# A change to a kernel

A Trainium2 kernel in raw Bass. Each change is traced through the code before it is run; then its result is given, and at the end why.

## The kernel

This version passes the check below. Parts that the changes do not touch are left out, as marked.

~~~python
import concourse.bass as bass
from concourse import mybir
from contextlib import ExitStack
NODES, EDGES, D, DE, DG = 6250, 100000, 256, 64, 128
P = 125
T, ET = NODES // P, EDGES // P
GT = 2
G, N = T // GT, GT * P
EB = 10
B = ET // EB
K = 5
HID0, HID1, HID2 = 512, 512, 1024
E, CAP = 8, 977
# ... lines 14 to 16 left out
CB = (4, 12, 8, 8, 8, 20, 8, 8, 4)
CFIRST = tuple(sum(CB[:c]) for c in range(len(CB)))
CLAST = tuple(CFIRST[c] + CB[c] - 1 for c in range(len(CB)))
GA = 14
BR = 128
TB = -(-NODES // BR)
CG = tuple(-(-((EB * P * n + TB * (BR - 1)) // BR) // GA) for n in CB)
GFIRST = tuple(sum(CG[:c]) for c in range(len(CB)))
NGA = sum(CG)
CW = DE + 1
RW = CW + 2
PB = 7
ND = 5
DB = CFIRST[ND]
CAPS = (2, 3, 2, 2, 2)
RANGES = ((288, (0, 1), 0), (352, (2,), 0), (464, (3,), 0), (304, (4,), 0), (304, (4,), 304))
SPAN = (288, 288, 352, 464, 608)
FIRST_OF = (0, 0, 2, 3, 4)
NK = 48
KD = GA * sum(CG[:ND]) + max(CAPS)
# ... lines 37 to 44 left out
WN = 96
HB0 = 2 * DB
NHB = 2 * B - HB0
NB = NODES + 128
IW = 128 + E
# ... lines 50 to 53 left out
SW = 100
WIDE_AT = NGA - CG[-1]
# ... lines 56 to 61 left out
ROW_PARTS = (slice(0, 120), slice(120, P))
PW = 16 * len(ROW_PARTS)
CT = ET // G
ZSEM = (0, 1, 2, 2, 3, 3, 4, 4, 4)
HW = EB // 2
# ... lines 67 to 74 stand in the diff
    def __init__(self, sem=None):
        self.sem, self.base, self.k = sem, 0, 0
    def up(self):
        self.k += 1
        return 1
    def value(self):
        return self.base + self.k
def in_turns(eng, steps, body, total, head, tail, unit, first=0):
    per = 0
    for g in range(first, first + head):
        had = steps.value()
        body(g)
        per = steps.value() - had
    start = steps.value()
    with eng.Fori((first + head) // unit, (total - tail) // unit) as i:
        for s in range(unit):
            g = i * unit + s
            steps.base, steps.k = start + (g - first - head) * per, 0
            body(g, s)
            assert steps.k == per
    steps.base, steps.k = start + (total - tail - first - head) * per, 0
# ... lines 96 to 105 stand in the diff
    f32, f32r, bf16, i32, u32 = mybir.dt.float32, mybir.dt.float32r, mybir.dt.bfloat16, mybir.dt.int32, mybir.dt.uint32
    ALU, ACT, AX = mybir.AluOpType, mybir.ActivationFunctionType, mybir.AxisListType.X
    ctx = ExitStack()
    with ctx:
# ... lines 110 to 150 left out
        before = sb("before", [P, P])
        ones_all = sb("ones", [128, P])
        ones = ones_all[0:P, :]
        iota_f = sb("lo_iota", [128, 2 * P])
        lo_iota = iota_f[0:P, :]
# ... lines 156 to 161 left out
        windows = sb("windows", [1, 2 * B])
        met = sb("met", [P, 1])
        in_order = sb("in_order", [1, 1], i32)
        away = sb("away", [P, 2, EB])
        iota_i = sb("iota_i", [128, 2 * P], i32)
        neg_half = sb("neg_half", [P, T])
        stat = sb("stat", [P, 2, GT, 6])
# ... lines 169 to 175 left out
        stat5 = sb("stat5", [P, 5, 6])
        mv5 = sb("mv5", [P, 5, 2])
        mv1 = sb("mv1", [P, T, 2])
        rstd1 = sb("rstd1", [P, T])
# ... lines 180 to 182 left out
        dis = sb("dis", [P, T])
# ... lines 184 to 199 left out
        gw = sb("gw", [128, 2, E])
        gb = sb("gb", [P, E])
        b1E = sb("b1E", [128, 2, 8])
        b2E = sb("b2E", [P, 2, D])
        ps = ctx.enter_context(nc.psum_tensor("ps", [128, 8, 512], f32))
# ... lines 205 to 208 left out
        S, o = cut(big, P, o, 2 * EB * P)
# ... lines 210 to 212 left out
        S = S.rearrange("p (s t q) -> p s t q", s=2, t=EB)
# ... lines 214 to 224 left out
        bk_ge, o = cut(ends, TB, o, GA * max(CG))
# ... lines 226 to 293 left out
        accT = big[:, 0:2 * NB].rearrange("p (c n) -> p c n", c=2)
# ... lines 295 to 321 left out
        row3 = xg_area[:, 16 * T:(16 + XW - D) * T].rearrange("p (t c) -> p t c", t=T)
# ... lines 323 to 334 left out
        acc_gate = wk_area[0:P, 0:2 * T * E].rearrange("p (t c e) -> p t c e", t=T, c=2)
        x_gate = yb[:, :, :, :].rearrange("p s t d -> p (s t d)")[:, 0:T * E]
        x_now = xh[:, 0, 0, :]
        xT1 = ends[:, KEPT:KEPT + 2 * P].rearrange("p (c n) -> p c n", c=2)
        id_gw = hT_flat[:, 3608:3608 + 2 * IW].rearrange("p (c n) -> p c n", c=2)
        tile_end, gate_sum = g50[:, 14, 0:E], g50[:, 15, 0:E]
# ... lines 341 to 356 left out
        logit3, sum3, mean3, hot3 = (r.rearrange("p (t e) -> p t e", t=T) for r in (logit, sum_part, mean_part, expert_hot))
# ... lines 358 to 384 left out
        x3_v = x3_rows.rearrange("(t p) d -> p t d", p=P)
        s_dve, s_pool = sem("dve_steps"), sem("pool_steps")
# ... lines 387 to 389 left out
        s_hist, s_histp, s_pos, s_words = sem("bucket_args"), sem("bucket_products"), sem("positions_set"), sem("place_words_set")
# ... lines 391 to 406 left out
        s_router, s_rprod, s_e1, s_e1x = sem("router_mean_ids_rows"), sem("router_products"), sem("router_args"), sem("softmax_exps")
# ... lines 408 to 415 left out
        s_onto, s_offs, s_gk, s_pair, s_acc = sem("window_select_set"), sem("window_offsets_set"), [sem(f"half_block_gathered{i}") for i in range(4)], sem("window_sums_in_psum"), sem("window_sums_added")
        s_idx = sem("step_indices_set")
        s_dvf, s_branch, s_fzd, s_fs = sem("dve_steps_unsorted"), sem("branch_zeros_set"), sem("node_tables_zeroed"), sem("node_tables_summed")
        s_drow = [sem(f"dst_rows_then_tables_in{i}") for i in range(2)]
        s_mt = [sem(f"msg_scattered{k}") for k in range(K)]
        s_v3, s_r3, s_t3, s_t3e, s_l3 = sem("ln3_var"), sem("ln3_rstd"), sem("x_T_in_psum"), sem("x_T_in_sbuf"), sem("gate_parts_set")
        s_gate, s_grk = sem("gate_args_probs_onehot_slots"), sem("gate_ranks_then_tokens_in_psum")
        s_rows, s_prob = [sem(f"x3_rows_written{i}") for i in range(2)], sem("probabilities_written")
# ... lines 424 to 435 left out
        s_accT, ACCT = s_cmm, G
        s_upd, UPD = s_h0, 4 * G
        s_hplo, HPLO = s_h1, 2 * G
        s_endk, ENDK = s_raw, 32
        s_tabs, TABS = s_t1, G
        s_lnb, LNB = s_v0, 1
        s_z, Z1 = s_csel, G
        s_yr, YR = s_hist, 3 * len(CB)
# ... lines 444 to 450 stand in the diff
        QN = E * ST // GT
        QE = ST // GT
        HALF = (2, 3, 6, 7)
        HALF0 = (2, 3, 6, 1)
        def chunk_of(b):
            return max(c for c in range(len(CB)) if CFIRST[c] <= b)
# ... lines 457 to 462 left out
        def _(sp):
# ... lines 464 to 528 left out
            def store_h(g, s=None):
                last = isinstance(g, int) and g == G - 1
# ... lines 531 to 540 left out
                for p in ROW_PARTS:
                    sp.dma_start(h_v[p, bass.ds(g * GT, GT), :], row_[p]).then_inc(s_hlast[0] if last else s_hw[0], 16)
                for p in ROW_PARTS:
                    sp.dma_start(hp_v[p, bass.ds(g * GT, GT), :], part_[p, :, :, :].bitcast(f32).rearrange("p t k d -> p t (k d)")).then_inc(s_hlast[1] if last else s_hw[1], 16)
            in_turns(sp, steps, store_h, G, 2, 3, 2)
            sp.wait_ge(s_hw[1], PW * (G - 1))
            def load_h(r, h, q, i, slot):
# ... lines 548 to 559 stand in the diff
                    turns(sp, r, h_turn)
            def load_dst(b, s=None):
                s = b % 2 if s is None else s
# ... lines 563 to 568 left out
            def load_tables(g, s=None):
                s = g % 2 if s is None else s
                if not (isinstance(g, int) and g < 2):
# ... lines 572 to 586 stand in the diff
                sp.wait_ge(s_upd, UPD + g + 1)
                for p in ROW_PARTS:
                    sp.dma_start(x3_v[p, n, 0:D], x[p, n, :]).then_inc(s_rows[s], 16)
# ... lines 590 to 602 stand in the diff
            sp.wait_ge(s_gate, 3)
            with nc.allow_non_contiguous_dma(reason="three columns of the experts' rows"):
                for p in ROW_PARTS:
                    sp.dma_start(x3_v[p, :, D:XW], row3[p]).then_inc(s_prob, 16)
            for i in range(2):
                sp.wait_ge(s_rows[i], PW * ((G + 1 - i) // 2))
# ... lines 609 to 621 left out
        def _(act):
# ... lines 623 to 778 left out
            def h_copy(g, s):
                last = isinstance(g, int) and g == G - 1
# ... lines 781 to 845 left out
            def select_nodes(hb, slot):
                if not (isinstance(hb, int) and hb < 4):
                    act.wait_ge(s_pair, hb - 3)
                for i in range(HW):
                    i_ = act.activation(onto[:, slot, i, :], lo_iota[:, 0:WN], ACT.Abs, bias=not_dst[:, bass.ds((HB0 + hb) * HW + i, 1)])
# ... lines 851 to 853 left out
            def adjacency_copy(r, q, i):
                w, s = RANGES[r][0], q % 2
                act.wait_ge(s_adj, ADJ + q + 12 * i + 1)
# ... lines 857 to 865 stand in the diff
                i_ = act.activation(xT1, ps[:, 7, 0:2 * P].rearrange("p (c n) -> p c n", c=2), ACT.Copy)
# ... lines 867 to 877 stand in the diff
                            gate_tile(w)
                    elif r == 3 and isinstance(w, int) and w == T:
                        last_gate_tile()
                    hb = r * 16 + i * 4 + m + 2
                    if not (isinstance(hb, int) and hb + 1 >= NHB):
                        sources(hb + 1, (m + 3) % 4, r * 4 + i + (m + 3) // 4)
                    if not (isinstance(hb, int) and hb >= NHB):
# ... lines 885 to 893 left out
            def msg_copy(b, s=None):
                s = b % 2 if s is None else s
                act.wait_ge(s_mmm, b + 1)
                if not (isinstance(b, int) and b < 2):
# ... lines 898 to 907 stand in the diff
                act.activation(xTg[:, s], ps[:, 2 + s, 0:2 * N].rearrange("p (c n) -> p c n", c=2), ACT.Copy).then_inc(s_t3e, 1)
            act.wait_ge(s_sched, 1)
            act.wait_ge(s_back, SPARE + 64)
# ... lines 911 to 919 stand in the diff
                for k in range(K):
                    for c in range(8):
                        act.dma_start(node_sum[k].rearrange("(p t) d -> p (t d)", p=P)[:, c * 1632:(c + 1) * 1632], z2[:, 0:1632]).then_inc(s_fzd, 16)
                in_turns(act, steps, msg_copy, B, 2, 2, 2)
                act.wait_ge(s_fzd, 16 * 8 * K)
                in_turns(act, Steps(), gate_copy, G, 4, 3, 2)
                act.activation(gate_sum, ps[0:P, 5, 0:E], ACT.Copy).then_inc(s_t3e, 1)
# ... lines 927 to 955 left out
            def expert(e, es=None):
                last = isinstance(e, int) and e == E - 1
# ... lines 958 to 978 left out
        def _(pool):
# ... lines 980 to 1013 left out
            def root(ready, done, n, out_, in_):
                pool.wait_ge(ready, n)
                nc.gpsimd.tensor_tensor(out_, in_, neg_half[:, 0:in_.shape[1]], ALU.pow).then_inc(done, 1)
# ... lines 1017 to 1078 left out
            def messages(b, s=None):
# ... lines 1080 to 1083 left out
                for i in range(EB):
                    k = i % K
                    if not (isinstance(b, int) and b == 0 and i < K):
                        pool.wait_ge(s_mt[k], b * (16 * EB // K) + 16 * (i // K))
# ... lines 1088 to 1124 stand in the diff
                gather(0, 0)
                in_turns(pool, steps, messages, B, 2, 2, 2)
                root(s_v3, s_r3, 1, row3[:, :, 1:2].rearrange("p t a -> p (t a)"), rstd1[:, :])
            for c in range(T // EB):
# ... lines 1129 to 1131 left out
                nc.gpsimd.tensor_tensor(token_parts[:, c % 2, :, 0, :], hi_hot[:, c % 2],
                                        hi_iota[:, c * EB:(c + 1) * EB].unsqueeze(2).to_broadcast([P, EB, E * ST]), ALU.mult).then_inc(s_tp[1], 1)
# ... lines 1134 to 1179 left out
        def _(dve):
            v = nc.vector
            st = Steps(s_dve)
            unsorted = Steps(s_dvf)
            def settle(c=st):
                dve.wait_ge(c.sem, c.value())
# ... lines 1186 to 1291 left out
            def x_stats(b, s=None, c=st):
                tiles = b * 5
# ... lines 1294 to 1315 left out
            for c in range(ND):
                b_ = EB * CFIRST[FIRST_OF[c]]
                v.tensor_scalar(windows[:, 2 * CFIRST[c]:2 * (CLAST[c] + 1)], dst_f[0:1, b_:b_ + 1].to_broadcast([1, 2 * CB[c]]),
                                float(NB - SPAN[c]), None, ALU.min).then_inc(s_dve, st.up())
            v.tensor_copy(windows[:, HB0:2 * B], dst_f[0:1, HB0 * HW:ET].rearrange("a (b k) -> a b k", k=HW)[:, :, 0:1].rearrange("a b k -> a (b k)")).then_inc(s_sch, 1)
            v.tensor_scalar(bk_ge[0:1, 0:ND * TB], btab[0:1, 0:ND * TB], float(min(CAPS)), None, ALU.is_gt).then_inc(s_dve, st.up())
            settle()
# ... lines 1323 to 1328 stand in the diff
            v.tensor_tensor(not_dst.rearrange("p (b k) -> p b k", k=HW), ps[0:P, 3, 0:2 * B].unsqueeze(2).to_broadcast([P, 2 * B, HW]),
                            dst_f.rearrange("p (b k) -> p b k", k=HW), ALU.subtract).then_inc(s_dve, st.up())
            settle()
            v.tensor_scalar(hits[0], not_dst, 0.0, None, ALU.is_le).then_inc(s_dve, st.up())
            settle()
            for first, last, span in [(CFIRST[c], CLAST[c] + 1, SPAN[c]) for c in range(ND)] + [(DB, B, WN)]:
                n = slice(first * EB, last * EB)
                v.scalar_tensor_tensor(hits[1][:, n], not_dst[:, n], -float(span), hits[0][:, n], ALU.is_gt, ALU.mult).then_inc(s_dve, st.up())
            settle()
            v.tensor_reduce(met[:, :], hits[1], AX, ALU.add).then_inc(s_sch, 1)
# ... lines 1339 to 1526 left out
            def ffn0(g, s=None):
                fixed = isinstance(g, int)
                s = g % 2 if s is None else s
                xs = x[:, bass.ds(g * GT, GT), :]
# ... lines 1531 to 1571 left out
            def add_window(hb, s):
                word = dve.value_load(at_words[0:1, bass.ds(hb, 1)], min_val=0, max_val=NODES)
                word = nc.s_assert_within(word, 0, NODES, skip_runtime_bounds_check_because="a window starts at a node")
                rows = accT[:, :, bass.ds(word, WN)]
# ... lines 1576 to 1579 left out
            def add_range(r):
# ... lines 1581 to 1585 left out
                for c in range(2):
                    rows = accT[:, c, bass.ds(word, w)]
# ... lines 1588 to 1590 left out
            def select_edges(r, h, q, i):
                w, n = RANGES[r][0], STEP_TILES[r]
                s = q % 2
                if not (isinstance(i, int) and q + 12 * i < 2):
                    dve.wait_ge(s_adj, ADJ + q + 12 * i - 1)
                v.tensor_tensor(node_sel[:, s, 0:n, :], near[:, 0:BR].unsqueeze(1).to_broadcast([BR, n, BR]),
# ... lines 1597 to 1606 stand in the diff
            sorted_ = Steps(s_tabs)
            sorted_.base = TABS
            def in_order_sums():
                v.tensor_copy(near[:, 0:2 * P], iota_f[:, :]).then_inc(s_tabs, sorted_.up())
                v.tensor_scalar(near[:, 2 * P:4 * P], iota_f[:, :], 2.0 * P, None, ALU.add).then_inc(s_tabs, sorted_.up())
                for c in range(2):
                    v.tensor_copy(id_gw[:, c, 0:128], ident[:, :]).then_inc(s_tabs, sorted_.up())
                    v.tensor_copy(id_gw[:, c, 128:IW], gw[:, c, :]).then_inc(s_tabs, sorted_.up())
                v.tensor_copy(at_words, windows[0:1, HB0:2 * B]).then_inc(s_tabs, sorted_.up())
# ... lines 1616 to 1626 left out
                for k, (r, c) in enumerate(MADD):
                    o_ = sum(CAPS[j] for j in RANGES[r][1] if j < c)
                    n = STEP_TILES[r]
                    v.tensor_tensor(dst_rel[:, REL_AT[r]:REL_AT[r] + TB * n].rearrange("p (h k) -> p h k", h=TB)[:, :, o_:o_ + CAPS[c]],
                                    kept_dst[:, KEPT_AT[r]:KEPT_AT[r] + TB * n].rearrange("p (h k) -> p h k", h=TB)[:, :, o_:o_ + CAPS[c]],
                                    to_rel[k], ALU.add).then_inc(s_tabs, sorted_.up())
                settle(sorted_)
                for r in range(len(RANGES)):
                    select_edges(r, 0, r * TB, 0)
# ... lines 1636 to 1664 stand in the diff
                    xs = x[:, n, :].rearrange("p a d -> p (a d)")
                    i_ = v.scalar_tensor_tensor(xs, acc[:, n, :].rearrange("p a d -> p (a d)"), dis[:, n], xs, ALU.mult, ALU.add)
                i_.then_inc(s_upd, 1)
            def msg_select(b, s, turn):
                c = unsorted
                dve.wait_ge(s_drow[s], turn * 16)
# ... lines 1671 to 1679 left out
            def sum_tables(g, s, turn):
                c = unsorted
                dve.wait_ge(s_drow[s], turn * (16 * K) + 16 * (B // 2))
                for k in range(1, K):
                    o_ = acc[:, bass.ds(g * GT, GT), :] if k == K - 1 else yb[:, s]
# ... lines 1685 to 1688 left out
            def gate_constants(c):
# ... lines 1690 to 1693 left out
                v.tensor_copy(hi_keys, lo_iota[:, 1:1 + E * ST]).then_inc(c.sem, c.up())
                v.tensor_scalar(lo_keys, lo_iota[:, 0:128], -float(P), None, ALU.add).then_inc(c.sem, c.up())
                v.tensor_scalar(left, e_iota[:, :], -1.0, float(E), ALU.mult, ALU.add).then_inc(c.sem, c.up())
                v.tensor_scalar(one_up, n_iota[:, 0:1], 1.0, None, ALU.add).then_inc(c.sem, c.up())
# ... lines 1698 to 1732 stand in the diff
                by_turns(msg_select, (0, B), unsorted)
                by_turns(sum_tables, (0, G - 1), unsorted)
                sum_tables(G - 1, 0, G // 2 + 1)
                dve.wait_ge(s_fs, G)
                in_turns(dve, Steps(), add_rows, G, 2, 1, 2)
                dve.wait_ge(s_upd, UPD + G)
                in_turns(dve, unsorted, x3_stats, T // 5, 2, 0, 2)
                v.memset(acc_gate, 0.0).then_inc(unsorted.sem, unsorted.up())
                dve.wait_ge(s_l3, G)
                v.tensor_copy(x_gate, ps[0:P, 6, 0:T * E]).then_inc(unsorted.sem, unsorted.up())
# ... lines 1743 to 1749 stand in the diff
            def ts(o_, i0, c1, c2, op0, op1=ALU.bypass):
                v.tensor_scalar(o_, i0, c1, c2, op0, op1).then_inc(s_dve, st.up())
                settle()
            def red(o_, i_, op):
                v.tensor_reduce(o_, i_, AX, op).then_inc(s_dve, st.up())
# ... lines 1755 to 1824 left out
            def expert_out(e, es=None):
                fixed = isinstance(e, int)
                es = e % 2 if es is None else es
                for j in range(QE):
# ... lines 1829 to 1831 left out
                    last = fixed and e == E - 1
# ... lines 1833 to 1879 left out
        def _(pe):
# ... lines 1881 to 2050 left out
            def hidden0(g, s):
                pe.wait_ge(s_xlo, g + 1)
                for i in range(4):
                    if not (isinstance(g, int) and g == 0):
                        pe.wait_ge(s_hBe, g * 4 + (i - 3))
                    for m in (2 * i, 2 * i + 1):
                        f = slice(m * 128, (m + 1) * 128)
                        o_ = ps[:, HALF0[i], m % 2 * N:(m % 2 + 1) * N]
# ... lines 2059 to 2063 left out
            def ffn0(g, s=None):
# ... lines 2065 to 2076 left out
                for t in range(GT):
                    rows, o_ = slice(t * P, (t + 1) * P), ps[0:P, 4 + s, t * D:(t + 1) * D]
# ... lines 2079 to 2119 left out
            def gate_tile(w):
                fixed = isinstance(w, int)
                pe.wait_ge(s_t3e, w + 1)
                if not (fixed and w == 0):
                    for c in range(2):
                        i_ = mm(ps[0:P, 7, 2 * P:2 * P + E], xT1[:, c, :], gw[:, c, :], start=(c == 0), stop=(c == 1))
                if not (fixed and w == T):
# ... lines 2127 to 2145 stand in the diff
                    if r:
# ... lines 2147 to 2159 stand in the diff
                    pe.wait_ge(s_gk[2 * s + j], turns * (16 * HW))
                if not first:
                    pe.wait_ge(s_mcp, b)
# ... lines 2163 to 2165 left out
            def T3(g, s):
                pe.wait_ge(s_upd, UPD + g + 1)
# ... lines 2168 to 2173 left out
            def gate_mm(g):
# ... lines 2175 to 2177 left out
                pe.wait_ge(s_t3e, g + 1)
                for t in range(GT):
                    for c in range(2):
                        i_ = mm(ps[0:P, 6, (g * GT + t) * E:(g * GT + t + 1) * E], xTg[:, s, c, t * P:(t + 1) * P], gw[:, c, :], start=(c == 0), stop=(c == 1))
# ... lines 2182 to 2193 stand in the diff
                with pe.Fori(1, B // 2) as i:
# ... lines 2195 to 2201 stand in the diff
            pe.wait_ge(s_gate, 2)
            mm(ps[0:P, 3, 0:T * E], ones_b, expert_hot, start=True, stop=True)
            mm(ps[0:P, 2, 0:T * E], before_b, expert_hot, start=True, stop=True).then_inc(s_grk, 1)
# ... lines 2205 to 2220 left out
            def hidden5(q, s, es):
                pe.wait_ge(s_t5lo, q + 1)
                for i in range(4):
                    if not (isinstance(q, int) and q == 0):
                        pe.wait_ge(s_h5e, q * 4 + (i - 3))
                    for m in (2 * i, 2 * i + 1):
                        f = slice(m * 128, (m + 1) * 128)
                        for c in range(2):
                            o_ = ps[:, HALF[i], m % 2 * N:(m % 2 + 1) * N]
# ... lines 2230 to 2233 left out
            def out5(q, s, es):
# ... lines 2235 to 2238 left out
                for t in range(GT):
                    rows, o_ = slice(t * P, (t + 1) * P), ps[0:P, 4 + s, t * D:(t + 1) * D]
# ... lines 2241 to 2245 left out
            def expert(e, es=None):
                last = isinstance(e, int) and e == E - 1
# ... lines 2248 to 2281 left out
~~~

## The check

Each version is built for the chip and then run in the instruction-level simulator with its race detector on. The run must end, and the outputs must be finite and agree with the reference within bounds. A version can fail by a data race, a semaphore race, a deadlock, NaN or inf, wrong values, a read of memory that it has not written, or a refusal by the build. The simulator fills memory that was never written with NaN and refuses most reads of bytes that still belong to an earlier tile.

## Change 1, to the kernel above

~~~diff
--- before.py
+++ after.py
@@ -67,8 +67,16 @@
 MEAN, RSTD, PROB = range(D, D + 3)
 XW = D + 3
 EPS = 1e-5
-GATE_BATCHES = ((0, 6), (6, 12), (12, 18), (18, 23))
-GATE_LAST = GATE_BATCHES[-1][1] * GT
+MIDDLE = {h: h - 64 if h < 74 else h - 32 for h in range(64, 78)}
+BEHIND = {h: h - 38 for h in range(52, 80)}
+TURN_OF = {}
+for h in range(52, 80):
+    for tile in ([MIDDLE[h]] if h in MIDDLE else []) + [BEHIND[h]]:
+        TURN_OF[tile] = (len(TURN_OF), h // 4)
+EARLY = len(TURN_OF)
+LATE_SUMS = (5, 6, 23, 24)
+EARLY_TILES = (slice(14, 46), slice(0, 10))
+LATE_TILES = (slice(10, 14), slice(46, 50))
 OUT_COPIES = 5
 FMAX = 3.4028234663852886e38
 class Steps:
@@ -96,10 +104,8 @@
     for g in range(total - tail, total):
         body(g)
 def turns(eng, r, turn):
-    turn(r, 0)
-    with eng.Fori(1, 3) as i:
+    for i in range(4):
         turn(r, i)
-    turn(r, 3)
 def uses(g, s, each):
     return g * (each // 2) + (each - s * (each // 2))
 def build(nc, a, out):
@@ -444,7 +450,7 @@
         s_spare, SPARE = s_back, 16
         s_hlast, HLAST = [s_cst, s_wA], [160, 64]
         s_m3, M3 = s_pos, len(CB)
-        s_gl, GL = s_words, len(CB)
+        s_lns, LNS = s_rprod, 2
         s_col64, COL64 = s_deg, 1
         s_wide, WIDE = s_bAset, 1
         s_tp, TP = [s_bA, s_bAset], [1, WIDE + CG[-1]]
@@ -548,12 +554,23 @@
                 if not (isinstance(i, int) and q + 12 * i < 3):
                     sp.wait_ge(s_prod, PROD + q + 12 * i - 2)
                 sp.dma_start(h_in_r[:, slot].bitcast(f32).rearrange("p k d -> p (k d)"), h_parts.rearrange("(b p) d -> b p d", p=BR)[bass.ds(h, 1)].rearrange("a p d -> p (a d)")).then_inc(s_hin[slot], 16)
+            def store_group(g, rows):
+                n = slice(g * GT, (g + 1) * GT)
+                sp.wait_ge(s_upd, UPD + (EARLY + LATE_SUMS.index(g) if g in LATE_SUMS else max(TURN_OF[k][0] for k in range(g * GT, (g + 1) * GT))) + 1)
+                for p in ROW_PARTS:
+                    sp.dma_start(x3_v[p, n, 0:D], x[p, n, :]).then_inc(rows, 16)
+            def store_turn(turn):
+                for g in range(G):
+                    if g not in LATE_SUMS and max(TURN_OF[k][1] for k in range(g * GT, (g + 1) * GT)) == turn:
+                        store_group(g, s_rows[7 <= g < 19])
             def h_turn(r, i):
                 if isinstance(i, int) and (r, i) == (0, 3):
                     sp.wait_ge(s_hlast[1], HLAST[1] + PW)
                 for k in range(12):
                     q = r * TB + k + 1
                     load_h(r, i * 12 + k + 1, q, i, q % 3)
+                    if k == 5:
+                        store_turn(r * 4 + i - 1)
             def load_parts():
                 for r in range(len(RANGES)):
                     load_h(r, 0, r * TB, 0, r * TB % 3)
@@ -572,15 +589,6 @@
                     sp.wait_ge(s_fs, g - 1)
                 for k in range(K):
                     sp.dma_start(tab[:, s, k], ns_v[k][:, bass.ds(g * GT, GT), :]).then_inc(s_drow[s], 16)
-            with sp.If_eq(sp.to_reg(sp.value_load(in_order[0:1, 0:1], min_val=0, max_val=1)), 1):
-                load_parts()
-            with sp.Else():
-                sp.wait_ge(s_hlast[1], HLAST[1] + PW)
-                sp.wait_ge(s_branch, 1)
-                in_turns(sp, steps, load_dst, B, 2, 2, 2)
-                for k in range(K):
-                    sp.wait_ge(s_mt[k], 16 * EB // K * B)
-                in_turns(sp, steps, load_tables, G, 2, 3, 2)
             def store_x3(g, s=None):
                 s = g % 2 if s is None else s
                 n = bass.ds(g * GT, GT)
@@ -590,13 +598,27 @@
             def load_weights(e, s):
                 sp.dma_start(w1E[:, s], a["L1_ffn_w1"][bass.ds(e, 1)].rearrange("a (c p) f -> p (a c) f", p=128)).then_inc(s_wE[s], 16)
                 sp.dma_start(w2E[:, s], a["L1_ffn_w2"][bass.ds(e, 1)].rearrange("a (c p) d -> p (a c) d", p=128)).then_inc(s_wE[s], 16)
+            with sp.If_eq(sp.to_reg(sp.value_load(in_order[0:1, 0:1], min_val=0, max_val=1)), 1):
+                load_parts()
+                store_turn(19)
+                sp.wait_ge(s_upd, UPD + EARLY + 1)
+                load_weights(0, 0)
+                for g in LATE_SUMS:
+                    store_group(g, s_rows[0])
+            with sp.Else():
+                sp.wait_ge(s_hlast[1], HLAST[1] + PW)
+                sp.wait_ge(s_branch, 1)
+                in_turns(sp, steps, load_dst, B, 2, 2, 2)
+                for k in range(K):
+                    sp.wait_ge(s_mt[k], 16 * EB // K * B)
+                in_turns(sp, steps, load_tables, G, 2, 3, 2)
+                sp.wait_ge(s_upd, UPD + 1)
+                load_weights(0, 0)
+                in_turns(sp, steps, store_x3, G, 2, 3, 2)
             def load_biases(e, s):
                 with nc.allow_non_contiguous_dma(reason="a bias as a column"):
                     sp.dma_start(b1E[:, s], a["L1_ffn_b1"][bass.ds(e, 1)].rearrange("a (c p) -> p (a c)", p=128)).then_inc(s_wE[s], 16)
                 sp.dma_start(b2E[:, s], a["L1_ffn_b2"][bass.ds(e, 1)].rearrange("a d -> (a d)").partition_broadcast(P)).then_inc(s_wE[s], 16)
-            sp.wait_ge(s_upd, UPD + 1)
-            load_weights(0, 0)
-            in_turns(sp, steps, store_x3, G, 2, 3, 2)
             load_weights(1, 1)
             for e in range(2):
                 load_biases(e, e)
@@ -857,9 +879,18 @@
                 if not (isinstance(i, int) and q + 12 * i < 2):
                     act.wait_ge(s_prod, PROD + q + 12 * i - 1)
                 act.activation(adj[:, s, 0:w], ps[:, 2 + s, 0:w], ACT.Copy).then_inc(s_adje, 1)
+            def tile_copy(n):
+                act.wait_ge(s_accT, ACCT + TURN_OF[n][0] + 1)
+                act.activation(acc_gate[:, n], ps[0:P, 7, 0:2 * IW].rearrange("p (c n) -> p c n", c=2)[:, :, 128:IW], ACT.Copy).then_inc(s_l3, 1)
+            def acc_gate_copy(j, g):
+                b = j % 2 * 2
+                act.wait_ge(s_accT, ACCT + EARLY + j + 1)
+                act.activation(acc_gate[:, g * GT:(g + 1) * GT], ps[0:P, b:b + 2, 0:2 * IW].rearrange("p t (c n) -> p t c n", c=2)[:, :, :, 128:IW], ACT.Copy).then_inc(s_l3, 1)
             def gate_tile(w):
                 act.wait_ge(s_t3, w + 1)
-                if not (isinstance(w, int) and w == 0):
+                if isinstance(w, int) and w == 0:
+                    act.activation(gate_sum, ps[0:P, 7, 300:300 + E], ACT.Copy)
+                else:
                     act.activation(x_gate[:, bass.ds(w * E - E, E)], ps[0:P, 7, 2 * P:2 * P + E], ACT.Copy)
                 if not (isinstance(w, int) and w == T - 1):
                     act.activation(x_now, x[:, bass.ds(w + 1, 1), :].rearrange("p a d -> p (a d)"), ACT.Copy)
@@ -867,11 +898,16 @@
                 i_.then_inc(s_t3e, 1)
             def last_gate_tile():
                 act.wait_ge(s_t3, T + 1)
-                act.activation(x_gate[:, (T - 1) * E:T * E], ps[0:P, 7, 2 * P:2 * P + E], ACT.Copy)
+                act.activation(x_gate[:, (T - 1) * E:T * E], ps[0:P, 7, 2 * P:2 * P + E], ACT.Copy).then_inc(s_t3e, 1)
             def copy_turn(r, i):
                 for m in range(4):
+                    h = r * 16 + i * 4 + m
+                    if h - 1 in BEHIND:
+                        tile_copy(BEHIND[h - 1])
                     for k in range(3 * m, 3 * m + 3):
                         adjacency_copy(r, r * TB + k + 1, i)
+                        if k == 3 * m + 1 and h in MIDDLE:
+                            tile_copy(MIDDLE[h])
                     w = r * 16 + i * 4 + m - 1
                     if r < 3 or (r == 3 and isinstance(i, int) and w < T):
                         if not (isinstance(w, int) and w < 0):
@@ -898,10 +934,6 @@
                     for k in range(K):
                         act.wait_ge(s_mt[k], 16 * EB // K * (b - 1))
                 act.activation(ms[:, s].rearrange("p (h t) d -> p h (t d)", h=5), ps[0:P, 0:5, :], ACT.Copy).then_inc(s_mcp, 1)
-            def acc_gate_copy(g, s=None):
-                s = g % 2 if s is None else s
-                act.wait_ge(s_accT, ACCT + g + 1)
-                act.activation(acc_gate[:, bass.ds(g * GT, GT)], ps[0:P, 2 * s:2 * s + 2, 0:2 * IW].rearrange("p t (c n) -> p t c n", c=2)[:, :, :, 128:IW], ACT.Copy).then_inc(s_l3, 1)
             def gate_copy(g, s=None):
                 s = g % 2 if s is None else s
                 act.wait_ge(s_t3, g + 1)
@@ -911,9 +943,9 @@
             with act.If_eq(act.to_reg(act.value_load(in_order[0:1, 0:1], min_val=0, max_val=1)), 1):
                 act.activation(x_now, x[:, 0, :], ACT.Copy).then_inc(s_t3e, 1)
                 in_order_copies()
-                act.wait_ge(s_accT, ACCT + 1)
-                act.activation(gate_sum, ps[0:P, 5, 0:E], ACT.Copy)
-                in_turns(act, Steps(), acc_gate_copy, G, 2, 1, 2)
+                tile_copy(BEHIND[NHB - 1])
+                for j, g in enumerate(LATE_SUMS):
+                    acc_gate_copy(j, g)
             with act.Else():
                 act.wait_ge(s_branch, 1)
                 z2 = hT[0:P, 0, :, :].rearrange("p m n -> p (m n)")
@@ -1088,37 +1120,19 @@
                     pool.nop(nofuse=True)
                     nc.gpsimd.indirect_dma_start(node_sum[k], bass.IndirectOffsetOnAxis(idx_b[:, s, i:i + 1], 0),
                                                  ms[:, s, i, :], None, compute_op=ALU.add).then_inc(s_mt[k], 16)
-            def gate_logits(first, last):
-                n, k = slice(first * GT, last * GT), (last - first) * GT
-                l, y, m = logit3[:, n, :], sum3[:, n, :], mean3[:, n, :]
-                def a_token(r):
-                    return r.unsqueeze(2).to_broadcast([P, k, E])
-                def an_expert(r):
-                    return r.unsqueeze(1).to_broadcast([P, k, E])
-                def settle():
-                    pool.wait_ge(s_pool, steps.value())
-                pool.wait_ge(s_m3, M3 + last * GT)
-                nc.gpsimd.tensor_scalar(rstd1[:, n], mv1[:, n, 1:2].rearrange("p t a -> p (t a)"), EPS, None, ALU.add).then_inc(s_pool, steps.up())
-                nc.gpsimd.tensor_copy(row3[:, n, 0:1], mv1[:, n, 0:1]).then_inc(s_pool, steps.up())
-                settle()
-                nc.gpsimd.tensor_tensor(row3[:, n, 1:2].rearrange("p t a -> p (t a)"), rstd1[:, n], neg_half[:, 0:k], ALU.pow).then_inc(s_pool, steps.up())
-                pool.wait_ge(s_l3, last)
-                nc.gpsimd.tensor_tensor(y, acc_gate[:, n, 0, :], acc_gate[:, n, 1, :], ALU.add).then_inc(s_pool, steps.up())
-                nc.gpsimd.tensor_tensor(m, row3[:, n, 0:1].to_broadcast([P, k, E]), an_expert(gate_sum), ALU.mult).then_inc(s_pool, steps.up())
-                settle()
-                nc.gpsimd.tensor_tensor(y, y, a_token(dis[:, n]), ALU.mult).then_inc(s_pool, steps.up())
-                nc.gpsimd.tensor_tensor(m, x_gate.rearrange("p (t e) -> p t e", t=T)[:, n, :], m, ALU.subtract).then_inc(s_pool, steps.up())
-                settle()
-                nc.gpsimd.tensor_tensor(l, m, y, ALU.add).then_inc(s_pool, steps.up())
-                settle()
-                nc.gpsimd.tensor_tensor(l, l, row3[:, n, 1:2].to_broadcast([P, k, E]), ALU.mult).then_inc(s_pool, steps.up())
-                settle()
-                nc.gpsimd.tensor_tensor(l, l, an_expert(gb[:, :]), ALU.add).then_inc(s_gl, 1)
+            def ln3_root(tiles, done, by):
+                nc.gpsimd.tensor_scalar(rstd1[:, tiles], mv1[:, tiles, 1:2].rearrange("p t a -> p (t a)"), EPS, None, ALU.add).then_inc(s_pool, steps.up())
+                pool.wait_ge(s_pool, steps.value())
+                nc.gpsimd.tensor_tensor(row3[:, tiles, 1:2].rearrange("p t a -> p (t a)"), rstd1[:, tiles], neg_half[:, tiles], ALU.pow).then_inc(done, by)
             with pool.If_eq(pool.to_reg(pool.value_load(in_order[0:1, 0:1], min_val=0, max_val=1)), 1):
                 in_turns(pool, steps, gather_in_order, NHB, 4, 4, 4)
-                for first, last in GATE_BATCHES:
-                    gate_logits(first, last)
-                root(s_v3, s_r3, 1, row3[:, GATE_LAST:T, 1:2].rearrange("p t a -> p (t a)"), rstd1[:, GATE_LAST:T])
+                pool.wait_ge(s_m3, M3 + EARLY)
+                for tiles in EARLY_TILES:
+                    ln3_root(tiles, s_pool, steps.up())
+                pool.wait_ge(s_m3, M3 + EARLY + len(LATE_SUMS))
+                ln3_root(LATE_TILES[0], s_pool, steps.up())
+                pool.wait_ge(s_pool, steps.value())
+                ln3_root(LATE_TILES[1], s_r3, 1)
             with pool.Else():
                 pool.wait_ge(s_fzd, 16 * 8 * K)
                 pool.wait_ge(s_hlast[1], HLAST[1] + PW)
@@ -1323,6 +1337,21 @@
             v.tensor_scalar(bk_ge[0:1, TB:2 * TB], btab[0:1, TB:2 * TB], float(CAPS[1]), None, ALU.is_gt).then_inc(s_dve, st.up())
             settle()
             v.tensor_reduce(bk_ge[0:1, 250:251], bk_ge[0:1, 0:ND * TB], AX, ALU.add).then_inc(s_dve, st.up())
+            settle()
+            v.tensor_tensor(bk_ge[0:1, 0:2 * B - 1], windows[:, 0:2 * B - 1], windows[:, 1:2 * B], ALU.is_gt).then_inc(s_dve, st.up())
+            v.tensor_scalar(bk_ge[0:1, 159:187], lo_iota[0:1, 0:28], float(P), float(P * (BEHIND[52] + 1)), ALU.mult, ALU.add).then_inc(s_dve, st.up())
+            v.tensor_scalar(bk_ge[0:1, 187:191], lo_iota[0:1, 0:4], float(P), float(P * (MIDDLE[74] + 1)), ALU.mult, ALU.add).then_inc(s_dve, st.up())
+            for k, (at, bound, op) in enumerate(((CFIRST[3], 2.0 * N, ALU.is_lt), (CFIRST[4], 5.0 * N - RANGES[4][2], ALU.is_lt),
+                                                 (CFIRST[4], 7.0 * N - SPAN[4], ALU.is_gt), (DB, 5.0 * N, ALU.is_lt))):
+                v.tensor_scalar(bk_ge[0:1, 191 + k:192 + k], windows[:, 2 * at:2 * at + 1], bound, None, op).then_inc(s_dve, st.up())
+            settle()
+            v.tensor_tensor(bk_ge[0:1, 159:187], bk_ge[0:1, 159:187], windows[:, HB0 + 51:HB0 + 79], ALU.is_gt).then_inc(s_dve, st.up())
+            v.tensor_tensor(bk_ge[0:1, 187:191], bk_ge[0:1, 187:191], windows[:, HB0 + 73:HB0 + 77], ALU.is_gt).then_inc(s_dve, st.up())
+            settle()
+            v.tensor_reduce(bk_ge[0:1, 251:252], bk_ge[0:1, 0:195], AX, ALU.add).then_inc(s_dve, st.up())
+            settle()
+            v.tensor_tensor(bk_ge[0:1, 250:251], bk_ge[0:1, 250:251], bk_ge[0:1, 251:252], ALU.add).then_inc(s_dve, st.up())
+            settle()
             dve.wait_ge(s_schp, 1)
             for c in range(ND):
                 v.tensor_copy(btab[:, 2 * ND * TB + c:2 * ND * TB + c + 1], ps[:, 3, 2 * CFIRST[c]:2 * CFIRST[c] + 1]).then_inc(s_dve, st.up())
@@ -1597,10 +1626,44 @@
                                 kept_lo[:, bass.ds(h * n + KEPT_AT[r], n)].unsqueeze(2).to_broadcast([BR, n, BR]), ALU.is_equal)
                 v.tensor_tensor(dst_sel[:, s, 0:n * w].rearrange("p (k w) -> p k w", w=w), near[:, 0:w].unsqueeze(1).to_broadcast([BR, n, w]),
                                 dst_rel[:, bass.ds(h * n + REL_AT[r], n)].unsqueeze(2).to_broadcast([BR, n, w]), ALU.is_equal).then_inc(s_dsel2, 1)
+            def tile_added(n):
+                k = TURN_OF[n][0]
+                xs = x[:, n, :]
+                dve.wait_ge(s_l3, k + 1)
+                v.scalar_tensor_tensor(xs.rearrange("p (c d) -> p c d", c=2), ps[0:P, 7, 0:2 * IW].rearrange("p (c n) -> p c n", c=2)[:, :, 0:128],
+                                       dis[:, n:n + 1], xs.rearrange("p (c d) -> p c d", c=2), ALU.mult, ALU.add).then_inc(s_upd, 1)
+                dve.wait_ge(s_upd, UPD + k + 1)
+                dve.nop(nofuse=True)
+                v.bn_stats(stat5[:, k % 2, :], xs).then_inc(s_lns, 1)
+                dve.wait_ge(s_lns, LNS + k + 1)
+                dve.nop(nofuse=True)
+                v.bn_aggr(mv1[:, n, :], stat5[:, k % 2, :]).then_inc(s_m3, 1)
+            def add_sums(j, g):
+                dve.wait_ge(s_l3, EARLY + j + 1)
+                for t in range(GT):
+                    n = g * GT + t
+                    xs = x[:, n, :].rearrange("p (c d) -> p c d", c=2)
+                    i_ = v.scalar_tensor_tensor(xs, ps[0:P, j % 2 * 2 + t, 0:2 * IW].rearrange("p (c n) -> p c n", c=2)[:, :, 0:128], dis[:, n:n + 1], xs, ALU.mult, ALU.add)
+                i_.then_inc(s_upd, 1)
+            def ln3_stats(j, g):
+                dve.wait_ge(s_upd, UPD + EARLY + j + 1)
+                dve.nop(nofuse=True)
+                for t in range(GT):
+                    v.bn_stats(stat5[:, t, :], x[:, g * GT + t, :]).then_inc(s_lns, 1)
+                dve.wait_ge(s_lns, LNS + EARLY + 2 * j + 2)
+                dve.nop(nofuse=True)
+                for t in range(GT):
+                    i_ = v.bn_aggr(mv1[:, g * GT + t, :], stat5[:, t, :])
+                i_.then_inc(s_m3, 1)
             def select_turn(r, i):
                 for m in range(4):
+                    h = r * 16 + i * 4 + m
                     for k in range(3 * m, 3 * m + 3):
                         select_edges(r, i * 12 + k + 1, r * TB + k + 1, i)
+                        if k == 3 * m and h - 1 in MIDDLE:
+                            tile_added(MIDDLE[h - 1])
+                        if k == 3 * m + 1 and h - 1 in BEHIND:
+                            tile_added(BEHIND[h - 1])
                     hb = r * 16 + i * 4 + m - 1
                     if not (isinstance(hb, int) and hb < 0):
                         add_window(hb, (m + 1) % 2)
@@ -1636,29 +1699,11 @@
                     if r:
                         add_range(r - 1)
                     turns(dve, r, select_turn)
+                tile_added(BEHIND[NHB - 1])
                 add_window(NHB - 1, (NHB - 1) % 2)
                 add_range(len(RANGES) - 1)
-            def ln3_stats(g, s):
-                dve.wait_ge(s_upd, UPD + g + 1)
-                dve.nop(nofuse=True)
-                for t in range(GT):
-                    v.bn_stats(stat[:, s, t, :], x[:, bass.ds(g * GT + t, 1), :].rearrange("p a d -> p (a d)")).then_inc(s_tabs, sorted_.up())
-                settle(sorted_)
-                dve.nop(nofuse=True)
-                for t in range(GT):
-                    v.bn_aggr(mv1[:, g * GT + t, :], stat[:, s, t, :]).then_inc(s_m3, 1)
             def x3_stats(b, s=None):
                 x_stats(b, s, unsorted)
-            def add_sums(g, s=None):
-                s = g % 2 if s is None else s
-                dve.wait_ge(s_l3, g + 1)
-                for t in range(GT):
-                    n = bass.ds(g * GT + t, 1)
-                    xs = x[:, n, :].rearrange("p a (c d) -> p (a c) d", c=2)
-                    i_ = v.scalar_tensor_tensor(xs, ps[0:P, 2 * s + t, 0:2 * IW].rearrange("p (c n) -> p c n", c=2)[:, :, 0:128], dis[:, n], xs, ALU.mult, ALU.add)
-                i_.then_inc(s_upd, 1)
-                if not (isinstance(g, int) and g == 0):
-                    ln3_stats(g - 1, 1 - s)
             def add_rows(g, s=None):
                 for t in range(GT):
                     n = bass.ds(g * GT + t, 1)
@@ -1698,35 +1743,33 @@
                 v.tensor_scalar(tile_end, e_iota[:, :], float(P), None, ALU.mult).then_inc(c.sem, c.up())
                 settle(c)
                 v.memset(in_row.rearrange("p (e t) -> p e t", e=E)[:, :, 0:1], 0.0).then_inc(c.sem, c.up())
-            def gate_logits(first, c):
-                n, k = slice(first, T), T - first
-                l, y, m = logit3[:, n, :], sum3[:, n, :], mean3[:, n, :]
+            def gate_logits(c):
+                l, y, m = logit3, sum3, mean3
                 def step(o_, i0, i1, op):
                     v.tensor_tensor(o_, i0, i1, op).then_inc(c.sem, c.up())
                     settle(c)
-                v.tensor_scalar(rstd1[:, n], mv1[:, n, 1:2].rearrange("p t a -> p (t a)"), EPS, None, ALU.add).then_inc(s_v3, 1)
-                v.tensor_copy(row3[:, n, 0:1], mv1[:, n, 0:1]).then_inc(c.sem, c.up())
-                v.tensor_tensor(y, acc_gate[:, n, 0, :], acc_gate[:, n, 1, :], ALU.add).then_inc(c.sem, c.up())
+                v.tensor_copy(row3[:, :, 0:1], mv1[:, :, 0:1]).then_inc(c.sem, c.up())
+                v.tensor_tensor(y, acc_gate[:, :, 0, :], acc_gate[:, :, 1, :], ALU.add).then_inc(c.sem, c.up())
                 settle(c)
-                v.tensor_tensor(m, row3[:, n, 0:1].to_broadcast([P, k, E]), gate_sum.unsqueeze(1).to_broadcast([P, k, E]), ALU.mult).then_inc(c.sem, c.up())
-                step(y, y, dis[:, n].unsqueeze(2).to_broadcast([P, k, E]), ALU.mult)
-                step(m, x_gate.rearrange("p (t e) -> p t e", t=T)[:, n, :], m, ALU.subtract)
+                v.tensor_tensor(m, row3[:, :, 0:1].to_broadcast([P, T, E]), gate_sum.unsqueeze(1).to_broadcast([P, T, E]), ALU.mult).then_inc(c.sem, c.up())
+                step(y, y, dis[:, :].unsqueeze(2).to_broadcast([P, T, E]), ALU.mult)
+                step(m, x_gate.rearrange("p (t e) -> p t e", t=T), m, ALU.subtract)
                 step(l, m, y, ALU.add)
                 dve.wait_ge(s_r3, 1)
-                step(l, l, row3[:, n, 1:2].to_broadcast([P, k, E]), ALU.mult)
-                step(l, l, gb[:, :].unsqueeze(1).to_broadcast([P, k, E]), ALU.add)
+                step(l, l, row3[:, :, 1:2].to_broadcast([P, T, E]), ALU.mult)
+                step(l, l, gb[:, :].unsqueeze(1).to_broadcast([P, T, E]), ALU.add)
             dve.wait_ge(s_dis, 1)
             dve.wait_ge(s_back, SPARE + 64)
             with dve.If_eq(dve.to_reg(dve.value_load(in_order[0:1, 0:1], min_val=0, max_val=1)), 1):
                 in_order_sums()
                 gate_constants(sorted_)
-                for g in range(G):
-                    add_sums(g, g % 2)
-                ln3_stats(G - 1, (G - 1) % 2)
-                dve.wait_ge(s_m3, M3 + T)
-                dve.wait_ge(s_l3, G)
-                gate_logits(GATE_LAST, sorted_)
-                dve.wait_ge(s_gl, GL + len(GATE_BATCHES))
+                for j, g in enumerate(LATE_SUMS):
+                    add_sums(j, g)
+                    if j:
+                        ln3_stats(j - 1, LATE_SUMS[j - 1])
+                ln3_stats(len(LATE_SUMS) - 1, LATE_SUMS[-1])
+                dve.wait_ge(s_m3, M3 + EARLY + len(LATE_SUMS))
+                gate_logits(sorted_)
             with dve.Else():
                 dve.wait_ge(s_hrow, G)
                 v.memset(hT[:, 0, :, :], 0.0).then_inc(s_branch, 1)
@@ -1743,7 +1786,8 @@
                 settle(unsorted)
                 gate_constants(unsorted)
                 dve.wait_ge(s_t3e, G + 1)
-                gate_logits(0, unsorted)
+                v.tensor_scalar(rstd1[:, :], mv1[:, :, 1:2].rearrange("p t a -> p (t a)"), EPS, None, ALU.add).then_inc(s_v3, 1)
+                gate_logits(unsorted)
             def tt(o_, i0, i1, op):
                 v.tensor_tensor(o_, i0, i1, op).then_inc(s_dve, st.up())
                 settle()
@@ -2127,19 +2171,40 @@
                     for c in range(2):
                         i_ = tr(ps[:, 7, c * P:(c + 1) * P], x_now[:, c * 128:(c + 1) * 128], ident[0:P, 0:P])
                 i_.then_inc(s_t3, 1)
-            def gate_sums():
+            def gate_sums(o_):
                 for c in range(2):
-                    mm(ps[0:P, 5, 0:E], ones_all[:, :], gw[:, c, :], start=(c == 0), stop=(c == 1))
+                    mm(o_, ones_all[:, :], gw[:, c, :], start=(c == 0), stop=(c == 1))
+            def tile_sums(h, n):
+                k = TURN_OF[n][0]
+                pe.wait_ge(s_acc, h - 1)
+                if k == 0:
+                    pe.wait_ge(s_t3e, T + 2)
+                else:
+                    pe.wait_ge(s_upd, UPD + k)
+                for c in range(2):
+                    i_ = mm(ps[0:P, 7, c * IW:(c + 1) * IW], accT[:, c, n * P:(n + 1) * P], id_gw[:, c, :], start=True, stop=True)
+                i_.then_inc(s_accT, 1)
+            def sums_T(j, g):
+                if j >= 2:
+                    pe.wait_ge(s_upd, UPD + EARLY + j - 1)
+                for t in range(GT):
+                    for c in range(2):
+                        i_ = mm(ps[0:P, j % 2 * 2 + t, c * IW:(c + 1) * IW], accT[:, c, g * N + t * P:g * N + (t + 1) * P], id_gw[:, c, :], start=True, stop=True)
+                i_.then_inc(s_accT, 1)
             def sum_turn(r, i):
                 for m in range(4):
                     for k in range(3 * m, 3 * m + 3):
                         q = r * TB + k + 1
                         adjacency(r, q, i)
                         products(r, q - 1, i, first=(isinstance(i, int) and i == 0 and k == 0))
+                        if k == 3 * m + 1 and r * 16 + i * 4 + m in MIDDLE:
+                            tile_sums(r * 16 + i * 4 + m, MIDDLE[r * 16 + i * 4 + m])
                     window_sums(r * 16 + i * 4 + m, m, r * 4 + i + 1)
                     w = r * 16 + i * 4 + m
                     if r < 3 or (r == 3 and isinstance(i, int) and w <= T):
                         gate_tile(w)
+                    if w in BEHIND:
+                        tile_sums(w, BEHIND[w])
             def in_order_sums():
                 for r in range(len(RANGES)):
                     adjacency(r, r * TB, 0)
@@ -2147,13 +2212,6 @@
                         pe.wait_ge(s_radd, RADD + r)
                     turns(pe, r, sum_turn)
                     products(r, r * TB + TB - 1, 0, last=True)
-            def sums_T(g, s):
-                if g >= 2:
-                    pe.wait_ge(s_upd, UPD + g - 1)
-                for t in range(GT):
-                    for c in range(2):
-                        i_ = mm(ps[0:P, 2 * s + t, c * IW:(c + 1) * IW], accT[:, c, g * N + t * P:g * N + (t + 1) * P], id_gw[:, c, :], start=True, stop=True)
-                i_.then_inc(s_accT, 1)
             def msg_sums(b, s, turns, first=False):
                 pe.wait_ge(s_dsel, b + 1)
                 for j in range(2):
@@ -2182,12 +2240,12 @@
                 i_.then_inc(s_l3, 1)
             pe.wait_ge(s_hrow, G)
             with pe.If_eq(pe.to_reg(pe.value_load(in_order[0:1, 0:1], min_val=0, max_val=1)), 1):
+                gate_sums(ps[0:P, 7, 300:300 + E])
                 in_order_sums()
                 pe.wait_ge(s_acc, NHB)
                 pe.wait_ge(s_radd, RADD + len(RANGES))
-                gate_sums()
-                for g in range(G):
-                    sums_T(g, g % 2)
+                for j, g in enumerate(LATE_SUMS):
+                    sums_T(j, g)
             with pe.Else():
                 msg_sums(0, 0, 1, first=True)
                 msg_sums(1, 1, 1)
@@ -2195,7 +2253,7 @@
                     msg_sums(i * 2, 0, i + 1)
                     msg_sums(i * 2 + 1, 1, i + 1)
                 pe.wait_ge(s_mcp, B)
-                gate_sums()
+                gate_sums(ps[0:P, 5, 0:E])
                 T3(0, 0)
                 for g in range(G):
                     gate_mm(g)
~~~

### Trace

1. Hunks in order.
 - Constants: `MIDDLE`, `BEHIND`, `TURN_OF`, `EARLY`, `LATE_SUMS`, `EARLY_TILES` and `LATE_TILES` replace `GATE_BATCHES`.
 - `turns` becomes a Python loop.
 - `s_gl` is replaced by `s_lns, LNS = s_rprod, 2`.
 - SP: `store_group` and `store_turn` store x3 during the ranges; `load_weights(0, 0)` moves into the branches.
 - ACT: `tile_copy`, `acc_gate_copy(j, g)`, and an early `gate_sum` copy from bank 7 columns 300:308. `last_gate_tile` now increments `s_t3e`.
 - Pool: `gate_logits` is removed and `ln3_root` added, on `rstd1`, `row3`, `s_pool` and `s_r3`.
 - DVE: schedule checks in `bk_ge`, then `tile_added`, `add_sums`, `ln3_stats`, and `gate_logits` over all T.
 - PE: `tile_sums` into bank 7, `sums_T` for four groups, and `gate_sums(o_)`.

2. Constants. T = 50, G = 25, N = 250, B = 80, DB = 40, HB0 = 80, NHB = 80. `BEHIND` maps h 52..79 to tiles 14..41. `MIDDLE` maps 64..73 to 0..9 and 74..77 to 42..45. `EARLY` = 42. The remaining tiles are 10..13 and 46..49, which are groups 5, 6, 23, 24 = `LATE_SUMS`. `EARLY_TILES` 14:46 and 0:10 hold 32 + 10 = 42 tiles. The counts agree.

3. Is a tile summed before all its additions? `tile_sums` waits `s_acc >= h - 1`, so windows 0..h-2 are in. The check compares P*(15+j) with `windows[HB0+51+j]`, which is window h-1 for h = 52+j, and another check requires the windows to be non-decreasing. Range 4 begins at word + 304; the bounds 5N - 304 and 7N - 608 keep it inside nodes 1250..1750, tiles 10..13, which are late. Range 3 starts at the same word and spans 304, so it ends by 1446 and misses tiles 14 and up. Tiles 0..9 are summed in r = 4, after `pe.wait_ge(s_radd, RADD + r)` covers ranges 0..3. The order holds.

4. Does the bank 7 handshake cycle? At h = 64, PE issues middle tile 0 after `products` at k = 3m+1 and waits for tile 25 (h = 63) to be added. ACT runs `tile_copy(BEHIND[63])` at the start of h = 64. DVE adds tile 25 after its select at k = 1. PE's behind tile 26 then waits for tile 0. DVE adds it at h = 65, k = 3, after a select that needs only an adjacency PE has already issued. `add_window(63)` needs PE's earlier window sum. No cycle appears here.

5. First tile, k = 0: PE waits `s_t3e >= T + 2`. The increments are 1 for the first `x_now`, 50 for `gate_tile` w = 0..49, and 1 for the new one in `last_gate_tile`, giving 52 = T + 2. Those gate reads of x also precede the first `tile_added`.

6. `gate_sums` writes bank 7 columns 300:308. ACT copies them at w = 0 before the increment that releases PE's w = 1. The transposes at w = 0 use columns 0:250, so nothing overlaps. Whether `g50[:, 15]`, `acc_gate` or `row3` share bytes with live buffers at these earlier moments depends on lines left out.

7. DVE `tile_added` waits `s_l3 >= k + 1`, so ACT's read of bank 7 has finished before DVE reads it. The next PE write waits `s_upd >= UPD + k`. The statistics wait on `s_upd` and then `s_lns`. After 42 early tiles `s_lns` is LNS + 42; late group j waits LNS + 42 + 2j + 2, which matches two increments per group. Whether `s_rprod` stands at 2 beforehand is not printed.

8. `s_m3`: 42 increments from `tile_added`, then one per `ln3_stats` call, four in all. Pool waits M3 + 42 and M3 + 46, which match.

9. Pool's `ln3_root` accounting. The call is `ln3_root(tiles, s_pool, steps.up())`. Let V be `steps.value()` before it, equal to the semaphore once earlier Pool work is done; the removed `settle` waited on exactly this value.
 - Python evaluates the argument first. `steps.up()` raises the counter to V + 1 and returns 1 as `by`.
 - Inside, `tensor_scalar(...).then_inc(s_pool, steps.up())` raises the counter to V + 2. It is the only instruction issued so far, so the semaphore can reach only V + 1.
 - Then `pool.wait_ge(s_pool, steps.value())` waits for V + 2.
 - The other increment sits on the `pow` instruction, `.then_inc(done, by)`, which Pool issues only after this wait.

10. Could anything else raise `s_pool`? Its printed increments are Pool's own steps ("pool_steps"). The Trainium skill's PSUM page calls GpSimd's queue strict FIFO, so the later `pow` cannot run ahead of Pool's own wait. Could the counter start below the semaphore? `in_turns` restores `steps.base` to the full count before these calls, and the old `gate_logits` relied on the same equality. The suspicion stands: Pool stops at the first `ln3_root`, tiles 14:46.

11. Consequence. On this branch `s_r3` is incremented only by the final `ln3_root(LATE_TILES[1], s_r3, 1)`, which is never reached. DVE stops at `dve.wait_ge(s_r3, 1)` in `gate_logits`, and the gate and experts never start. The last call alone would have been safe, since its `by` is the literal 1.

12. Is the branch taken? It needs `in_order` = 1, whose inputs are not printed. The change tunes its checks to this kernel's own schedule, so the sorted path is evidently the one meant to run. On the `Else` path `root(s_v3, s_r3, 1, ...)` pairs with the new `s_v3` increment and would not stall.

13. Remaining places. `store_group` gives groups 7..18 to `s_rows[1]`, 12 groups, and 13 to `s_rows[0]`, the late four included. This equals the final waits of PW*13 and PW*12. SP's `store_turn(19)` waits on updates that DVE makes before Pool matters. `stat5` slot reuse stays on DVE's in-order queue.

14. Weighing. The early overlays are open but unprinted. The wait in `ln3_root` needs one increment more than can have been issued, on every schedule of the in-order branch. The forecast is a hang on Pool, with DVE, SP and PE stuck behind it.

Verdict before the run: it deadlocks (chance of passing: 4 in 100).

### Result

The version failed with a data race.

~~~text
RaceCondition: Single-core race (core 0)
WRITE(stat5) without proper synchronization with prior op READ(stat5) which is DVE instruction #2313, but this WRITE is only synchronized with DVE instructions through #2312.
Prior Instruction I-14428 : DVE BNStatsAggregate out=[dt.float32@mv1_set+20:[[100, 125], [1, 2]]] in=[dt.float32@stat5_set:[[30, 125], [1, 6]]] 
Current Instruction I-14435 : DVE BNStats out=[dt.float32@stat5_set:[[30, 125], [1, 6]]] in=[dt.float32@x_set+3072:[[12800, 125], [1, 256]]]  update:S[router_products]++1
~~~

## Trying a fix

`mv1_set+20` is tile 10 and `x_set+3072` tile 12: `ln3_stats(1, 6)` overwrites `stat5[:, 0]` while `ln3_stats(0, 5)` may still aggregate it. The loop issues `add_sums(2)` between them, but the second call waits only for UPD + EARLY + 2, raised by `add_sums(1)` before the first call. The earlier `s_lns` wait covers only statistics, DVE #2312; #2313 is the aggregation. The change's `ln3_stats` dropped the alternating slot. Queue order is no completion wait. The repair can wait for the previous group's last `bn_aggr`; `s_m3` already counts it. `tile_added` is safe: its `s_upd` increment follows the previous aggregation. Separately, steps 9 to 11 hold: `steps.up()` passed as an argument makes Pool wait one too high, so it must be evaluated at the `pow`, in both calls that do so.

~~~diff
--- before.py
+++ after.py
@@ -1124,14 +1124,14 @@
                 nc.gpsimd.tensor_scalar(rstd1[:, tiles], mv1[:, tiles, 1:2].rearrange("p t a -> p (t a)"), EPS, None, ALU.add).then_inc(s_pool, steps.up())
                 pool.wait_ge(s_pool, steps.value())
-                nc.gpsimd.tensor_tensor(row3[:, tiles, 1:2].rearrange("p t a -> p (t a)"), rstd1[:, tiles], neg_half[:, tiles], ALU.pow).then_inc(done, by)
+                nc.gpsimd.tensor_tensor(row3[:, tiles, 1:2].rearrange("p t a -> p (t a)"), rstd1[:, tiles], neg_half[:, tiles], ALU.pow).then_inc(done, by())
             with pool.If_eq(pool.to_reg(pool.value_load(in_order[0:1, 0:1], min_val=0, max_val=1)), 1):
                 in_turns(pool, steps, gather_in_order, NHB, 4, 4, 4)
                 pool.wait_ge(s_m3, M3 + EARLY)
                 for tiles in EARLY_TILES:
-                    ln3_root(tiles, s_pool, steps.up())
+                    ln3_root(tiles, s_pool, steps.up)
                 pool.wait_ge(s_m3, M3 + EARLY + len(LATE_SUMS))
-                ln3_root(LATE_TILES[0], s_pool, steps.up())
+                ln3_root(LATE_TILES[0], s_pool, steps.up)
                 pool.wait_ge(s_pool, steps.value())
-                ln3_root(LATE_TILES[1], s_r3, 1)
+                ln3_root(LATE_TILES[1], s_r3, lambda: 1)
             with pool.Else():
                 pool.wait_ge(s_fzd, 16 * 8 * K)
@@ -1648,4 +1648,5 @@
             def ln3_stats(j, g):
                 dve.wait_ge(s_upd, UPD + EARLY + j + 1)
+                dve.wait_ge(s_m3, M3 + EARLY + j)
                 dve.nop(nofuse=True)
                 for t in range(GT):
~~~

Before group j, M3 + EARLY + j has been raised by the 42 early tiles and j late groups, all earlier on DVE, so the wait is reachable and covers both aggregations. Pool's counter now rises once before each wait and once at the `pow`, matching the semaphore. The main risk is what Pool's hang hid: `row3` lies in `xg_area`, whose other uses are left out, and Pool now writes it before the last window is added. Passing is likelier than not. Chance of passing: 70 in 100.

The patched version passed the check.

The run confirms both hunks together; no run tested either alone, and the patched version was not run on a chip. The patch cures the race with a wait that also covers the slot's last read. Each late group's `bn_stats` now waits for the preceding aggregation to complete. Alternating the `stat5` slots by `j % 2` in `ln3_stats` would be another place to mend.

## Why change 1 failed

The rule comes from the message: between compute instructions of one engine such as DVE, reuse of a buffer needs a wait or an explicit drain that covers the earlier read, and queue order is not taken for one. Before the change, the alternating `stat[:, s, t, :]` slots meant that the next use of a slot waited for an `s_upd` increment issued after the slot's last aggregation.

For this pair a chip would likely be unharmed (not run). The Trainium skill's VectorE pages give one in-order queue and a pipe flush after each operation, though they add that an operation that is not held can start before the pipe is empty. Three operations stand between. Their measured hazard is read-after-write with no intervening operation.

The trace in hindsight. Step 13 went wrong: "`stat5` slot reuse stays on DVE's in-order queue". It took issue order as sufficient and never matched the wait against the aggregation. Writing out the `LATE_SUMS` loop shows it: `ln3_stats` runs one group behind `add_sums`, so its `s_upd` wait is already met by an older increment.

Steps 9 to 11 stand by the code's arithmetic, but no run shows this hang. The patched version lacks it, since it counts the `pow` after the wait. Step 14 named only the hang and never ranked the race: DVE reaches `ln3_stats(1, 6)` before its `s_r3` wait, so Pool's stall does not hold the race back.

To carry over. When a loop rewrites a scratch slot, and above all when slots lose their alternation, check that a wait before each rewrite needs, directly or through another engine's wait, an increment made by the slot's last read or by a later compute instruction of the engine that reads it, even on one engine, where an explicit drain serves too.
